# A change to a kernel

A Trainium2 kernel in Tile for eight cores. Each change is traced through the code before it is run; then its result is given, and at the end why.

## The inputs

From the reference program:

~~~python
kernel_name = 'mk_adj_preln_d1_adj_r2_481446'
_drawn_inputs = setup_float32
def setup_float32(seed: int=0):
    np.random.seed(seed)
    _w = jnp.asarray
    def _rec_inputs():
        import jax
        import jax.numpy as jnp
        _gk = jax.random.key(0)
        x = 7.22e-05 + 1 * jax.random.normal(jax.random.fold_in(_gk, 1), (64, 128, 1024), jnp.float32)
        _a = jax.random.bernoulli(jax.random.fold_in(_gk, 2), 0.125, (128, 128))
        _a = jnp.logical_or(_a, jnp.swapaxes(_a, -1, -2))
        _a = jnp.logical_or(_a, jnp.eye(128, dtype=bool))
        _af = _a.astype(jnp.float32)
        _af = _af * jax.random.uniform(jax.random.fold_in(_gk, 3), (128, 128), jnp.float32, 0.05, 0.27663)
        adj = _af
        return (x, adj)
    x, adj = _rec_inputs()
    def _L0_gnn_setup():
        import jax, jax.numpy as jnp
        import numpy as np
        N, B, T = (1024, 16, 128)
        key = jax.random.key(0)
        k1, k2, k3, k4 = jax.random.split(key, 4)
        x = jax.random.normal(k1, (B, T, N), dtype=jnp.float32)
        weight = jax.random.normal(k2, (T, T), dtype=jnp.float32) * (1.0 / np.sqrt(T))
        bias = jax.random.normal(k3, (T,), dtype=jnp.float32) * 0.01
        u = jax.random.uniform(k4, (N * N, 2), dtype=jnp.float32, minval=1e-06, maxval=1.0 - 1e-06)
        gumbel = -jnp.log(-jnp.log(u))
        return {'x': x, 'weight': weight, 'bias': bias, 'gumbel': gumbel}
    _L0_gnn_all = _L0_gnn_setup()
    _L0_gnn_in = {k: v for k, v in _L0_gnn_all.items() if k in ('bias', 'gumbel')}
    del _L0_gnn_all
    return {'x': x, 'adj': adj, 'L0_gnn_bias': _L0_gnn_in['bias'], 'L0_gnn_gumbel': _L0_gnn_in['gumbel']}
def setup_float32(seed=0):
    import zlib
    import numpy as np
    out = dict(_drawn_inputs(seed))
    spreads = {}
    factors = {'L0_gnn_bias': 8.0, 'L0_gnn_gumbel': 3.781}
    for name, (base, spread) in spreads.items():
        noise = np.random.default_rng([zlib.crc32(name.encode()), seed]).standard_normal(out[name].shape)
        drawn = base * np.exp(spread * noise) if base else spread * noise
        out[name] = jnp.asarray(drawn.astype(out[name].dtype))
    for name, factor in factors.items():
        out[name] = (out[name] * factor).astype(out[name].dtype)
    return out
def setup_inputs():
    return {k: jnp.asarray(v).astype(jnp.bfloat16) for k, v in setup_float32(0).items()}
~~~

## The kernel

This version passes the check below.

~~~python
from concourse import mybir
import concourse.bass as bass
from concourse.libnrt import ArmIdentity, get_dma_mask_from_physical
BF = mybir.dt.bfloat16
F32 = mybir.dt.float32
F16 = mybir.dt.float16
OP = mybir.AluOpType
ACT = mybir.ActivationFunctionType
ET = mybir.EngineType
GROUPS = [list(range(8))]
B, T, N, NB, NA = 8, 128, 1024, 8, 4
PACK = 2048.0
ROUND = 1.5 * 2.0 ** 34
def input_shard_spec():
    return {"x": (("core_a", "core_b", "hbm"), None, None)}
def _rank_map():
    table = {}
    for k in range(128):
        arm = ArmIdentity(k, n=128)
        table[arm.logical] = arm.pa
    return table
def kernel(tc, ins, outs):
    nc = tc.nc
    out = outs[0]
    x, wt, bias, gum = ins["x"], ins["adj"], ins["L0_gnn_bias"], ins["L0_gnn_gumbel"]
    phys = _rank_map()
    def pieces(b):
        n = (4, 4, 2, 2, 2, 1, 1, 1)[b]
        return [(i * N // n, (i + 1) * N // n) for i in range(n)]
    def n_sem(bs):
        return sum(len(pieces(b)) for b in bs)
    def links(rs):
        return sum(
            bin(get_dma_mask_from_physical(phys[r].phys, phys[0].phys)).count("1") for r in rs
        )
    ov = out[:, :, :].rearrange("(r b) t n -> b t r n", b=B)
    near_r, far_r, all_r = (1, 4), (4, 8), (1, 8)
    def own(b, lo, hi):
        nc.sync.dma_start(out=out[b][:, lo:hi], in_=xt[b][:, lo:hi])
    def others(oc, sem, slot, b, lo, hi, rr):
        src = slot[:, rr[0] - 1:rr[1] - 1, lo:hi]
        oc.wait_inc(sem, links(range(*rr)), acquire=[src])
        nc.sync.dma_start(out=ov[b][:, rr[0]:rr[1], lo:hi], in_=src)
    def ship(oc, bs, slot, sems, entry):
        for arm in tc.SwitchCoreId([ET.Pool], n=128):
            me = arm.logical % 8
            if me == 0:
                oc.wait_entry_barrier(synchronizes=entry)
                continue
            to = phys[arm.logical - me]
            mask = get_dma_mask_from_physical(arm.pa.phys, to.phys)
            for b in bs:
                for lo, hi in pieces(b):
                    oc.remote_dma(
                        slot(b)[:, me - 1, lo:hi], xt[b][:, lo:hi],
                        remote_sem=sems[b, lo][0 if me < 4 else 1],
                        pid=to.pnc, routing_id=to.rid, dma_engine_mask=mask,
                    )
    keep = tc.sbuf_pool(name="keep", bufs=1)
    keep_p = keep.__enter__()
    psum = tc.psum_pool(name="psum", bufs=4)
    psum_p = psum.__enter__()
    def bank(shape=(128, 512), dt=F32):
        return psum_p.tile(list(shape), dt, name="ps", tag="ps")
    def xbank():
        return psum_p.tile([128, 512], F32, name="px", tag="px")
    xt = [keep_p.tile([128, N], BF, name=f"x{b}") for b in range(B)]
    xw = keep_p.tile([128, NB, B, 128], BF, name="xw")
    wg = [keep_p.tile([128, 8, 256], BF, name=f"wg{q}") for q in range(4)]
    dvg = keep_p.tile([128, 8], F32, name="dvg")
    dbg = keep_p.tile([128, 8, 128], BF, name="dbg")
    bias_s = keep_p.tile([128, 1], BF, name="bias_s")
    bias_f = keep_p.tile([128, 1], F32, name="bias_f")
    wk = [keep_p.tile([128, 256], BF, name=f"wk{q}") for q in range(4)]
    ident = keep_p.tile([128, 128], BF, name="ident")
    ones_b = keep_p.tile([128, 128], BF, name="ones_b")
    recv_a = keep_p.tile([128, NA, 7, N], BF, name="recv_a")
    fin_pool = tc.sbuf_pool(name="fin", bufs=2)
    fin = fin_pool.__enter__()
    pro = tc.sbuf_pool(name="pro", bufs=1)
    pro_p = pro.__enter__()
    def sb(name, shape, dt=BF):
        return pro_p.tile(list(shape), dt, name=name)
    part = sb("part", [128, 8, 128])
    e1 = sb("e1", [128, 8, 128])
    xn_own = sb("xn_own", [128, 128])
    xn = sb("xn", [128, 8, 128])
    dp = sb("dp", [128, 8], F32)
    dvb = sb("dvb", [128, 8])
    dpg = sb("dpg", [128, 8, 8], F32)
    g_own = [sb(f"g_own{q}", [128, 128], F16) for q in range(4)]
    g = [sb(f"g{q}", [128, 8, 128], F16) for q in range(4)]
    w_s = sb("w_s", [128, 128])
    for b in range(B):
        nc.sync.dma_start(out=xt[b][:], in_=x[b])
    nc.sync.dma_start(out=w_s[:], in_=wt[:, :])
    eps_t = sb("eps_t", [128, 1], F32)
    tiny_t = sb("tiny_t", [128, 1], F32)
    warm = sb("warm", [128, 1], F32)
    nc.vector.memset(eps_t[:], 1e-5)
    nc.vector.memset(tiny_t[:], 1e-30)
    nc.scalar.activation(warm[:], eps_t[:], ACT.Abs_reciprocal_sqrt)
    nident = sb("nident", [128, 128])
    big = sb("big", [128, 128])
    unround_t = sb("unround_t", [128, 1], F32)
    nc.vector.memset(unround_t[:], -ROUND / PACK)
    nc.vector.memset(ones_b[:], 1.0)
    def eye(t, v):
        nc.gpsimd.memset(t, 0.0)
        nc.gpsimd.affine_select(
            out=t, in_=t, pattern=[[-1, 128]], compare_op=OP.not_equal,
            fill=v, base=0, channel_multiplier=1,
        )
    with tc.collective(
        replica_groups=GROUPS,
        shared_outs=[e1[:], xn[:], *[t[:] for t in g], *[w[:] for w in wg], dpg[:], recv_a[:]],
        sems=12 + 4 + n_sem(range(NA)),
    ) as cc:
      with tc.manual_schedule(engines={ET.PE, ET.Activation, ET.DVE, ET.Pool}):
        s = cc.sems
        pid = nc.partition_id()
        grow = sb("grow", [128, N, 2])
        gcol = sb("gcol", [128, NB, 128, 2])
        gv = gum[:, :].rearrange("(i j) c -> i (j c)", j=N)
        nc.sync.dma_start(
            out=grow[:].rearrange("p j c -> p (j c)"), in_=gv[bass.ds(pid * 128, 128), :]
        )
        nc.sync.dma_start(
            out=gcol[:].rearrange("p m j c -> p m (j c)"),
            in_=gv.rearrange("(m p) f -> p m f", p=128)[:, :, bass.ds(pid * 256, 256)],
        )
        nc.sync.dma_start(out=bias_s[:], in_=bias[:].rearrange("(p f) -> p f", f=1))
        eye(ident[:], 1.0)
        eye(nident[:], -1.0)
        eye(big[:], PACK)
        h = [sb(f"h{b}", [128, N]) for b in range(B)]
        wb = [sb(f"wb{b}", [128, 128]) for b in range(B)]
        diag = [sb(f"diag{b}", [128, 128]) for b in range(B)]
        spans = ((0, 224), (224, 512), (512, 736), (736, 1024))
        pavg = [bank((128, hi - lo)) for lo, hi in spans]
        negm = sb("negm", [128, B], F32)
        ssq = sb("ssq", [128, B], F32)
        rstd = sb("rstd", [128, B], F32)
        piv = sb("piv", [128, 2, 2], F32)
        stats = sb("stats", [128, 2, 6], F32)
        mv = sb("mv", [128, 2], F32)
        junk_v = sb("junk_v", [128, N])
        junk_a = sb("junk_a", [128, N])
        pend = []
        def xw_mm(b):
            for c in range(2):
                pxw = xbank()
                for mm in range(4):
                    m = c * 4 + mm
                    nc.tensor.matmul(
                        pxw[:, mm * 128:(mm + 1) * 128], h[b][:, m * 128:(m + 1) * 128], wb[b][:],
                        start=True, stop=True,
                    )
                pend.append((b, c, pxw))
        def xw_evac(n, eng=None):
            for _ in range(n):
                b, c, pxw = pend.pop(0)
                o, i = xw[:, c * 4:c * 4 + 4, b, :], pxw[:].rearrange("p (m o) -> p m o", m=4)
                if eng is nc.vector:
                    nc.vector.tensor_copy(o, i)
                else:
                    nc.scalar.copy(o, i)
        def col(t, b):
            return t[:, b:b + 1]
        def scaled(dst, src, b):
            nc.gpsimd.tensor_tensor(dst, src, col(rstd, b).to_broadcast([128, 128]), OP.mult)
        def total(b):
            nc.vector.tensor_scalar(
                junk_v[:], xt[b][:], -1.0 / N, 0.0, OP.mult, OP.add, accum_out=col(negm, b)
            )
        def square(b, shift):
            nc.scalar.activation(
                junk_a[:], xt[b][:], ACT.Square, bias=shift, accum_out=col(ssq, b)
            )
        def relu(b):
            nc.vector.tensor_scalar(h[b][:], xt[b][:], col(negm, b), 0.0, OP.add, OP.max)
        def root(s0, s1):
            nc.scalar.activation(
                rstd[:, s0:s1], ssq[:, s0:s1], ACT.Abs_reciprocal_sqrt, bias=eps_t[:], scale=1.0 / N
            )
        def avg_mm(b):
            for ps, (lo, hi) in zip(pavg, spans):
                nc.tensor.matmul(
                    ps[:], diag[b][:], h[b][:, lo:hi], start=(b == 1), stop=(b == 7)
                )
        d_row = sb("d_row", [128, N], F32)
        def keep_warm(n, src, ps):
            for _ in range(n):
                nc.tensor.matmul(ps[:], ident[:], src, start=True, stop=True)
        keep_warm(12, xt[0][:, 0:512], xbank())
        for b in range(2):
            nc.vector.tensor_scalar(piv[:, 0, b:b + 1], xt[b][:, 0:1], -1.0, None, OP.mult)
            square(b, piv[:, 0, b:b + 1])
            total(b)
            if b == 0:
                nc.gpsimd.tensor_scalar(h[0][:], xt[0][:], negm[:, 0:1], 0.0, OP.add, OP.max)
        nc.vector.tensor_tensor(piv[:, 1, :], piv[:, 0, :], negm[:, 0:2], OP.subtract)
        total(2)
        nc.vector.tensor_tensor(piv[:, 0, :], piv[:, 1, :], piv[:, 1, :], OP.mult)
        relu(1)
        nc.vector.scalar_tensor_tensor(
            ssq[:, 0:2], piv[:, 0, :], -float(N), ssq[:, 0:2], OP.mult, OP.add
        )
        nc.vector.tensor_scalar(ssq[:, 0:2], ssq[:, 0:2], 0.0, None, OP.max)
        total(3)
        square(2, col(negm, 2))
        root(0, 2)
        square(3, col(negm, 3))
        nc.vector.bn_stats(stats[:, 0, :], xt[4][:, 0:512])
        total(5)
        square(5, col(negm, 5))
        nc.vector.bn_stats(stats[:, 1, :], xt[4][:, 512:1024])
        total(6)
        root(2, 4)
        square(6, col(negm, 6))
        nc.vector.bn_aggr(mv[:], stats[:].rearrange("p k f -> p (k f)"))
        relu(2)
        nc.vector.tensor_scalar(col(ssq, 4), mv[:, 1:2], float(N), None, OP.mult)
        nc.vector.tensor_scalar(col(negm, 4), mv[:, 0:1], -1.0, None, OP.mult)
        total(7)
        root(4, 7)
        square(7, col(negm, 7))
        root(7, 8)
        relu(3)
        relu(4)
        relu(5)
        relu(6)
        relu(7)
        nc.vector.tensor_scalar(diag[7][:], ident[:], col(rstd, 7), None, OP.mult)
        for b in range(2):
            scaled(diag[b][:], ident[:], b)
        for b in range(2):
            scaled(wb[b][:], w_s[:], b)
        for b in range(2, 7):
            scaled(diag[b][:], ident[:], b)
        for b in range(2, 5):
            scaled(wb[b][:], w_s[:], b)
        for b in (1, 0):
            avg_mm(b)
        for b in range(2):
            xw_mm(b)
        for b in range(2, 8):
            avg_mm(b)
        pf = part[:].rearrange("p s f -> p (s f)")
        for i, (lo, hi) in enumerate(spans):
            (nc.scalar.copy if i % 2 else nc.vector.tensor_copy)(pf[:, lo:hi], pavg[i][:])
        inc = cc.remote_dma_broadcast_einops(
            e1[:], part[:], remote_sem=s[0], rearrange="R p S f -> S p R f"
        )
        cc.wait_inc(s[0], inc, acquire=[e1[:]])
        nc.gpsimd.tensor_tensor(d_row[:], grow[:, :, 1], grow[:, :, 0], OP.subtract)
        thr_row = sb("thr_row", [128, N], F32)
        pts = []
        for c in range(2):
            pt = bank()
            for mm in range(4):
                m = c * 4 + mm
                o = pt[:, mm * 128:(mm + 1) * 128]
                nc.tensor.matmul(o, gcol[:, m, :, 1], ident[:], start=True, stop=False)
                nc.tensor.matmul(o, gcol[:, m, :, 0], nident[:], start=False, stop=True)
            pts.append(pt)
        xw_evac(4)
        xw_mm(2)
        pa = bank([128, 128])
        for r in range(8):
            nc.tensor.matmul(pa[:], ident[:], e1[:, r, :], start=(r == 0), stop=(r == 7))
        sq = sb("sq", [128, 128])
        nrm = sb("nrm", [128, 128], F32)
        nc.scalar.activation(sq[:], pa[:], ACT.Square)
        pss = bank([128, 128])
        nc.tensor.matmul(pss[:], ones_b[:], sq[:], start=True, stop=True)
        nc.scalar.activation(nrm[:], pss[:], ACT.Abs_reciprocal_sqrt, bias=tiny_t[:])
        nc.vector.scalar_tensor_tensor(xn_own[:], nrm[:], 1.0 / 64e-12, pa[:], OP.min, OP.mult)
        inc = cc.remote_dma_broadcast_einops(
            xn[:], xn_own[:], remote_sem=s[1], repeat="R p f -> S p R f"
        )
        cc.wait_inc(s[1], inc, acquire=[xn[:]])
        nc.gpsimd.tensor_copy(bias_f[:], bias_s[:])
        for b in range(5, 8):
            scaled(wb[b][:], w_s[:], b)
        for c in range(2):
            nc.vector.tensor_tensor(
                thr_row[:, c * 512:(c + 1) * 512], d_row[:, c * 512:(c + 1) * 512], pts[c][:], OP.min
            )
        sl = thr_row[:, bass.ds(pid * 128, 128)]
        nc.vector.scalar_tensor_tensor(sl, ident[:], -1e30, sl, OP.mult, OP.add)
        xw_mm(3)
        xw_evac(2)
        xw_mm(4)
        xw_evac(4)
        nm_row = sb("nm_row", [128, N])
        adj = sb("adj", [128, N])
        nm_col = sb("nm_col", [128, NB, 128], F16)
        cnt = sb("cnt", [128, 6], F32)
        pcs = [bank() for _ in range(2)]
        pks = [bank() for _ in range(2)]
        pns = [xbank() for _ in range(2)]
        for c in range(2):
            nc.tensor.matmul(
                pcs[c][:], xn_own[:],
                xn[:, c * 4:c * 4 + 4, :].rearrange("p r f -> p (r f)"), start=True, stop=True,
            )
        keep_warm(1, h[2][:, 0:512], pks[0])
        for q in range(4):
            o = q % 2 * 256
            sl = slice(q * 256, q * 256 + 256)
            nc.vector.scalar_tensor_tensor(
                nm_row[:, sl], pcs[q // 2][:, o:o + 256], 1.0, thr_row[:, sl],
                OP.mult, OP.is_gt, accum_out=cnt[:, q:q + 1],
            )
        for q in range(4):
            pq = pks[q % 2][:, q // 2 * 128:q // 2 * 128 + 128]
            for c, w in enumerate((nident, big)):
                lo = (q * 2 + c) * 128
                nc.tensor.matmul(pq, w[:], nm_row[:, lo:lo + 128], start=(c == 0), stop=(c == 1))
            nc.scalar.copy(g_own[q][:], pq)
            inc = cc.remote_dma_broadcast_einops(
                g[q][:], g_own[q][:], remote_sem=s[2 + q], repeat="R p f -> S p R f"
            )
            cc.wait_inc(s[2 + q], inc, acquire=[g[q][:]])
            for m in (q * 2, q * 2 + 1):
                nc.tensor.matmul(
                    pns[q // 2][:, m % 4 * 128:m % 4 * 128 + 128],
                    nm_row[:, m * 128:m * 128 + 128], ident[:], start=True, stop=True,
                )
            if q == 2:
                nc.scalar.copy(
                    nm_col[:, 0:4, :], pns[0][:].rearrange("p (m f) -> p m f", m=4)
                )
        nc.scalar.copy(nm_col[:, 4:8, :], pns[1][:].rearrange("p (m f) -> p m f", m=4))
        xw_mm(5)
        xw_evac(2)
        nc.vector.tensor_reduce(cnt[:, 4:5], cnt[:, 0:4], mybir.AxisListType.X, OP.add)
        nc.vector.tensor_scalar(cnt[:, 5:6], cnt[:, 4:5], 1.0, -1e30, OP.is_le, OP.mult)
        for c in range(2):
            sl = slice(c * 512, c * 512 + 512)
            nc.vector.scalar_tensor_tensor(
                adj[:, sl], pcs[c][:], cnt[:, 5:6], d_row[:, sl], OP.add, OP.is_gt
            )
        sent = iter(s[7:12])
        def send_w(q, lo=0, hi=256):
            sem = next(sent)
            inc = cc.remote_dma_broadcast_einops(
                wg[q][:, :, lo:hi], wk[q][:, lo:hi], remote_sem=sem, repeat="R p f -> S p R f"
            )
            cc.wait_inc(sem, inc, acquire=[wg[q][:, :, lo:hi]])
        second = [sb(f"second{q}", [128, 128], F32) for q in range(4)]
        csq = [sb(f"csq{q}", [128, 256]) for q in range(4)]
        def weigh(q, lo, hi):
            nc.vector.tensor_tensor(
                wk[q][:, lo:hi], csq[q][:, lo:hi], adj[:, q * 256 + lo:q * 256 + hi], OP.mult
            )
        for q in range(4):
            pc = bank((128, 128))
            for r in range(8):
                nc.tensor.matmul(
                    pc[:], nm_col[:, r, :], g[q][:, r, :], start=(r == 0), stop=(r == 7)
                )
            first_m = sb(f"first{q}", [128, 128], F32)
            nc.vector.tensor_scalar(second[q][:], pc[:], PACK / 4, ROUND, OP.add, OP.add)
            if q in (1, 3):
                weigh(q - 1, 128, 256)
            nc.vector.scalar_tensor_tensor(
                first_m[:], second[q][:], ROUND, pc[:], OP.subtract, OP.subtract
            )
            if q in (1, 3):
                weigh(q - 1, 0, 128)
            if q == 1:
                send_w(0)
            if q == 2:
                weigh(1, 0, 256)
                send_w(1, 0, 128)
            nc.scalar.activation(
                csq[q][:, 128:256], second[q][:], ACT.Square, bias=unround_t[:], scale=1.0 / PACK
            )
            nc.scalar.activation(csq[q][:, 0:128], first_m[:], ACT.Square)
        weigh(3, 128, 256)
        weigh(3, 0, 128)
        xw_mm(6)
        xw_mm(7)
        pd = bank([128, 8])
        for k in range(NB):
            nc.tensor.matmul(
                pd[:, k:k + 1], wk[k // 2][:, (k % 2) * 128:(k % 2) * 128 + 128], ones_b[:, 0:1],
                start=True, stop=True,
            )
        nc.vector.tensor_copy(dp[:], pd[:])
        inc = cc.remote_dma_broadcast_einops(dpg[:], dp[:], remote_sem=s[6], repeat="R p f -> S p R f")
        cc.wait_inc(s[6], inc, acquire=[dpg[:]])
        send_w(1, 128, 256)
        for q in range(2, 4):
            send_w(q)
        keep_warm(4, nm_row[:, 0:512], bank())
        xw_evac(3)
        dd = sb("dd", [128, 4, 8], F32)
        nc.vector.tensor_reduce(
            dd[:, 0, :], dpg[:].rearrange("p r k -> p k r"), mybir.AxisListType.X, OP.add
        )
        nc.vector.tensor_scalar(dd[:, 1, :], dd[:, 0, :], 1.0, None, OP.max)
        nc.scalar.activation(dd[:, 2, :], dd[:, 1, :], ACT.Abs_reciprocal_sqrt)
        nc.vector.tensor_scalar(dd[:, 3, :], dd[:, 0, :], 1.0, None, OP.min)
        nc.vector.tensor_tensor(dvg[:], dd[:, 2, :], dd[:, 3, :], OP.mult)
        nc.vector.tensor_tensor(dvb[:], dd[:, 2, :], dd[:, 3, :], OP.mult)
        nc.gpsimd.tensor_tensor(
            xw[:, 7, 0], xw[:, 7, 0], dvg[:, 7:8].to_broadcast([128, 128]), OP.mult
        )
        for m in range(5):
            nc.vector.tensor_scalar(xw[:, m, 0], xw[:, m, 0], dvg[:, m:m + 1], None, OP.mult)
        for m in range(5, NB - 1):
            nc.scalar.activation(xw[:, m, 0], xw[:, m, 0], ACT.Copy, scale=dvg[:, m:m + 1])
        def part_mm(po, b, lo, hi, ms=range(8)):
            for q in range(lo // 256, hi // 256):
                for m in ms:
                    nc.tensor.matmul(
                        po[:, q * 256 - lo:q * 256 - lo + 256],
                        xw[:, m, b, :], wg[q][:, m, :],
                        start=(m == ms[0]), stop=(m == ms[-1]),
                    )
        def finish(po, b, lo, hi):
            tmp = fin.tile([128, 512], F32, name="tmp")
            nc.vector.tensor_tensor(
                tmp[:, 0:hi - lo], po[:, 0:hi - lo],
                dbg[:, lo // 128:hi // 128, :].rearrange("p r f -> p (r f)"), OP.mult,
            )
            xs = xt[b][:, lo:hi]
            nc.vector.scalar_tensor_tensor(xs, tmp[:, 0:hi - lo], bias_f[:], xs, OP.add, OP.add)
        def cuts(b):
            n = 256 if b < 2 else 512
            return [(lo, lo + n) for lo in range(0, N, n)]
        first = [(0, q * 256, q * 256 + 256) for q in range(4)]
        banks = {}
        dbb = [bank() for _ in range(2)]
        def spread(r0, r1):
            c = r0 // 4
            for r in range(r0, r1):
                nc.tensor.matmul(
                    dbb[c][:, (r - c * 4) * 128:(r - c * 4 + 1) * 128],
                    dvb[:, r:r + 1].to_broadcast([128, 128]), ident[:], start=True, stop=True,
                )
            o = (r0 - c * 4) * 128
            nc.scalar.copy(
                dbg[:, r0:r1, :].rearrange("p r f -> p (r f)"), dbb[c][:, o:o + (r1 - r0) * 128]
            )
        spread(0, 2)
        for i, p in enumerate(first):
            banks[p] = bank() if i < 2 else xbank()
            part_mm(banks[p], *p, ms=(0, 5, 1, 7, 2, 6, 3, 4) if i == 0 else range(8))
            finish(banks[p], *p)
            if i == 0:
                spread(2, 4)
                spread(4, 8)
                xw_evac(1)
        for b0, b1 in ((1, 2), (2, 4), (4, 8)):
            for m in range(NB):
                v = xw[:, m, b0:b1].rearrange("p b o -> p (b o)")
                nc.scalar.activation(v, v, ACT.Copy, scale=dvg[:, m:m + 1])
        for b in range(1, B):
            for i, (lo, hi) in enumerate(cuts(b)):
                po = bank() if i % 2 else xbank()
                part_mm(po, b, lo, hi)
                finish(po, b, lo, hi)
      it = iter(cc.sems[12:])
      sems = {
          (b, lo): [next(it), next(it)] if b == 0 else [next(it)] * 2
          for b in range(NA) for lo, _ in pieces(b)
      }
      ship(cc, range(NA), lambda b: recv_a[:, b], sems, [recv_a[:]])
      with tc.If(pid == 0):
          ps = pieces(0)
          own(0, *ps[0])
          for i, p in enumerate(ps):
              others(cc, sems[0, p[0]][0], recv_a[:, 0], 0, *p, near_r)
              if i < 3:
                  own(0, *ps[i + 1])
              others(cc, sems[0, p[0]][1], recv_a[:, 0], 0, *p, far_r)
          for b in range(1, NA):
              for lo, hi in pieces(b):
                  own(b, lo, hi)
                  others(cc, sems[b, lo][0], recv_a[:, b], b, lo, hi, all_r)
    pro.__exit__(None, None, None)
    rpool = tc.sbuf_pool(name="rpool", bufs=1)
    rp = rpool.__enter__()
    recv_b = rp.tile([128, B - NA, 7, N], BF, name="recv_b")
    rest = range(NA, B)
    with tc.collective(replica_groups=GROUPS, shared_outs=[recv_b[:]], sems=n_sem(rest), stream="out") as oc:
        it = iter(oc.sems)
        sems = {(b, lo): [next(it)] * 2 for b in rest for lo, _ in pieces(b)}
        ship(oc, rest, lambda b: recv_b[:, b - NA], sems, [recv_b[:]])
        with tc.If(pid == 0):
            for b in rest:
                for lo, hi in pieces(b):
                    own(b, lo, hi)
                    others(oc, sems[b, lo][0], recv_b[:, b - NA], b, lo, hi, all_r)
    rpool.__exit__(None, None, None)
    fin_pool.__exit__(None, None, None)
    psum.__exit__(None, None, None)
    keep.__exit__(None, None, None)
~~~

## The check

Each version is built for the chip and then run in the instruction-level simulator with its race detector on. The run must end, and the outputs must be finite and agree with the reference within bounds. A version can fail by a data race, a semaphore race, a deadlock, NaN or inf, wrong values, a read of memory that it has not written, or a refusal by the build. The simulator fills memory that was never written with NaN and refuses most reads of bytes that still belong to an earlier tile. Tile gives a tile its slot at its first write; tiles of one tag take their slots in the order in which the code first writes them, while other ready work may be reordered; a deadlock over slots is found when the kernel is built.

## Change 1, to the kernel above

~~~diff
--- before.py
+++ after.py
@@ -68,10 +68,10 @@
     xw = keep_p.tile([128, NB, B, 128], BF, name="xw")
     wg = [keep_p.tile([128, 8, 256], BF, name=f"wg{q}") for q in range(4)]
     dvg = keep_p.tile([128, 8], F32, name="dvg")
-    dbg = keep_p.tile([128, 8, 128], BF, name="dbg")
+    dbg = keep_p.tile([128, N], BF, name="dbg")
     bias_s = keep_p.tile([128, 1], BF, name="bias_s")
     bias_f = keep_p.tile([128, 1], F32, name="bias_f")
-    wk = [keep_p.tile([128, 256], BF, name=f"wk{q}") for q in range(4)]
+    wk = keep_p.tile([128, N], BF, name="wk")
     ident = keep_p.tile([128, 128], BF, name="ident")
     ones_b = keep_p.tile([128, 128], BF, name="ones_b")
     recv_a = keep_p.tile([128, NA, 7, N], BF, name="recv_a")
@@ -81,15 +81,16 @@
     pro_p = pro.__enter__()
     def sb(name, shape, dt=BF):
         return pro_p.tile(list(shape), dt, name=name)
-    part = sb("part", [128, 8, 128])
-    e1 = sb("e1", [128, 8, 128])
+    part = sb("part", [128, 2, 8, 64])
+    e1 = sb("e1", [128, 2, 8, 64])
     xn_own = sb("xn_own", [128, 128])
-    xn = sb("xn", [128, 8, 128])
+    xn = sb("xn", [128, 2, 8, 64])
     dp = sb("dp", [128, 8], F32)
     dvb = sb("dvb", [128, 8])
     dpg = sb("dpg", [128, 8, 8], F32)
-    g_own = [sb(f"g_own{q}", [128, 128], F16) for q in range(4)]
-    g = [sb(f"g{q}", [128, 8, 128], F16) for q in range(4)]
+    pack = ((0, 128), (256, 128), (512, 128), (768, 64), (896, 64))
+    g_own = [sb(f"g_own{lo}", [128, n], F16) for lo, n in pack]
+    g = [sb(f"g{lo}", [128, 8, n], F16) for lo, n in pack]
     w_s = sb("w_s", [128, 128])
     for b in range(B):
         nc.sync.dma_start(out=xt[b][:], in_=x[b])
@@ -114,7 +115,7 @@
     with tc.collective(
         replica_groups=GROUPS,
         shared_outs=[e1[:], xn[:], *[t[:] for t in g], *[w[:] for w in wg], dpg[:], recv_a[:]],
-        sems=12 + 4 + n_sem(range(NA)),
+        sems=15 + 4 + n_sem(range(NA)),
     ) as cc:
       with tc.manual_schedule(engines={ET.PE, ET.Activation, ET.DVE, ET.Pool}):
         s = cc.sems
@@ -122,13 +123,17 @@
         grow = sb("grow", [128, N, 2])
         gcol = sb("gcol", [128, NB, 128, 2])
         gv = gum[:, :].rearrange("(i j) c -> i (j c)", j=N)
-        nc.sync.dma_start(
-            out=grow[:].rearrange("p j c -> p (j c)"), in_=gv[bass.ds(pid * 128, 128), :]
-        )
-        nc.sync.dma_start(
-            out=gcol[:].rearrange("p m j c -> p m (j c)"),
-            in_=gv.rearrange("(m p) f -> p m f", p=128)[:, :, bass.ds(pid * 256, 256)],
-        )
+        gt = gv.rearrange("(m p) f -> p m f", p=128)
+        for i in range(2):
+            nc.sync.dma_start(
+                out=grow[i * 64:i * 64 + 64].rearrange("p j c -> p (j c)"),
+                in_=gv[i * 512:i * 512 + 512][bass.ds(pid * 64, 64), :],
+            )
+        for i in range(2):
+            nc.sync.dma_start(
+                out=gcol[:, :, i * 64:i * 64 + 64, :].rearrange("p m j c -> p m (j c)"),
+                in_=gt[:, :, i * 1024:i * 1024 + 1024][:, :, bass.ds(pid * 128, 128)],
+            )
         nc.sync.dma_start(out=bias_s[:], in_=bias[:].rearrange("(p f) -> p f", f=1))
         eye(ident[:], 1.0)
         eye(nident[:], -1.0)
@@ -147,13 +152,15 @@
         junk_v = sb("junk_v", [128, N])
         junk_a = sb("junk_a", [128, N])
         pend = []
+        def owned(t, r):
+            return t[:].rearrange("p (h r i) -> p h r i", h=2, r=8)[:, :, r, :]
         def xw_mm(b):
             for c in range(2):
                 pxw = xbank()
                 for mm in range(4):
                     m = c * 4 + mm
                     nc.tensor.matmul(
-                        pxw[:, mm * 128:(mm + 1) * 128], h[b][:, m * 128:(m + 1) * 128], wb[b][:],
+                        pxw[:, mm * 128:(mm + 1) * 128], owned(h[b], m), wb[b][:],
                         start=True, stop=True,
                     )
                 pend.append((b, c, pxw))
@@ -246,14 +253,16 @@
             xw_mm(b)
         for b in range(2, 8):
             avg_mm(b)
-        pf = part[:].rearrange("p s f -> p (s f)")
+        pf = part[:].rearrange("p h s f -> p (h s f)")
         for i, (lo, hi) in enumerate(spans):
             (nc.scalar.copy if i % 2 else nc.vector.tensor_copy)(pf[:, lo:hi], pavg[i][:])
-        inc = cc.remote_dma_broadcast_einops(
-            e1[:], part[:], remote_sem=s[0], rearrange="R p S f -> S p R f"
-        )
-        cc.wait_inc(s[0], inc, acquire=[e1[:]])
-        nc.gpsimd.tensor_tensor(d_row[:], grow[:, :, 1], grow[:, :, 0], OP.subtract)
+            if i % 2:
+                c = i // 2
+                inc = cc.remote_dma_broadcast_einops(
+                    e1[:, c], part[:, c], remote_sem=s[c], rearrange="R p S f -> S p R f"
+                )
+                cc.wait_inc(s[c], inc, acquire=[e1[:, c]])
+        nc.vector.tensor_tensor(d_row[:], grow[:, :, 1], grow[:, :, 0], OP.subtract)
         thr_row = sb("thr_row", [128, N], F32)
         pts = []
         for c in range(2):
@@ -264,35 +273,38 @@
                 nc.tensor.matmul(o, gcol[:, m, :, 1], ident[:], start=True, stop=False)
                 nc.tensor.matmul(o, gcol[:, m, :, 0], nident[:], start=False, stop=True)
             pts.append(pt)
-        xw_evac(4)
-        xw_mm(2)
-        pa = bank([128, 128])
-        for r in range(8):
-            nc.tensor.matmul(pa[:], ident[:], e1[:, r, :], start=(r == 0), stop=(r == 7))
-        sq = sb("sq", [128, 128])
-        nrm = sb("nrm", [128, 128], F32)
-        nc.scalar.activation(sq[:], pa[:], ACT.Square)
-        pss = bank([128, 128])
-        nc.tensor.matmul(pss[:], ones_b[:], sq[:], start=True, stop=True)
-        nc.scalar.activation(nrm[:], pss[:], ACT.Abs_reciprocal_sqrt, bias=tiny_t[:])
-        nc.vector.scalar_tensor_tensor(xn_own[:], nrm[:], 1.0 / 64e-12, pa[:], OP.min, OP.mult)
-        inc = cc.remote_dma_broadcast_einops(
-            xn[:], xn_own[:], remote_sem=s[1], repeat="R p f -> S p R f"
-        )
-        cc.wait_inc(s[1], inc, acquire=[xn[:]])
+        xw_evac(2)
+        def threshold(c):
+            sl = slice(c * 512, c * 512 + 512)
+            nc.vector.tensor_tensor(thr_row[:, sl], d_row[:, sl], pts[c][:], OP.min)
+            ps = slice(c * 64, c * 64 + 64)
+            own = thr_row[ps, sl][:, bass.ds(pid * 64, 64)]
+            nc.vector.scalar_tensor_tensor(own, ident[ps, ps], -1e30, own, OP.mult, OP.add)
+        threshold(0)
+        sq = sb("sq", [128, 2, 64])
+        nrm = sb("nrm", [128, 2, 64], F32)
+        pas = [bank((128, 128)) for _ in range(2)]
+        for c in range(2):
+            pa, pss = pas[c][:, 0:64], pas[c][:, 64:128]
+            for r in range(8):
+                nc.tensor.matmul(pa, ident[:], e1[:, c, r, :], start=(r == 0), stop=(r == 7))
+            nc.scalar.activation(sq[:, c], pa, ACT.Square)
+            nc.tensor.matmul(pss, ones_b[:], sq[:, c], start=True, stop=True)
+            nc.scalar.activation(nrm[:, c], pss, ACT.Abs_reciprocal_sqrt, bias=tiny_t[:])
+            mine = xn_own[:, c * 64:c * 64 + 64]
+            nc.vector.scalar_tensor_tensor(mine, nrm[:, c], 1.0 / 64e-12, pa, OP.min, OP.mult)
+            inc = cc.remote_dma_broadcast_einops(
+                xn[:, c], mine, remote_sem=s[2 + c], repeat="R p f -> S p R f"
+            )
+            cc.wait_inc(s[2 + c], inc, acquire=[xn[:, c]])
+        threshold(1)
         nc.gpsimd.tensor_copy(bias_f[:], bias_s[:])
         for b in range(5, 8):
             scaled(wb[b][:], w_s[:], b)
-        for c in range(2):
-            nc.vector.tensor_tensor(
-                thr_row[:, c * 512:(c + 1) * 512], d_row[:, c * 512:(c + 1) * 512], pts[c][:], OP.min
-            )
-        sl = thr_row[:, bass.ds(pid * 128, 128)]
-        nc.vector.scalar_tensor_tensor(sl, ident[:], -1e30, sl, OP.mult, OP.add)
+        xw_mm(2)
+        xw_evac(2)
         xw_mm(3)
         xw_evac(2)
-        xw_mm(4)
-        xw_evac(4)
         nm_row = sb("nm_row", [128, N])
         adj = sb("adj", [128, N])
         nm_col = sb("nm_col", [128, NB, 128], F16)
@@ -300,40 +312,46 @@
         pcs = [bank() for _ in range(2)]
         pks = [bank() for _ in range(2)]
         pns = [xbank() for _ in range(2)]
-        for c in range(2):
+        def send_g(j):
+            lo, n = pack[j]
+            pq = pks[j % 2][:, j // 2 * 128:j // 2 * 128 + n]
+            for c, w in enumerate((nident, big)):
+                nc.tensor.matmul(
+                    pq, w[:], nm_row[:, lo + c * n:lo + c * n + n], start=(c == 0), stop=(c == 1)
+                )
+            nc.scalar.copy(g_own[j][:], pq)
+            inc = cc.remote_dma_broadcast_einops(
+                g[j][:], g_own[j][:], remote_sem=s[4 + j], repeat="R p f -> S p R f"
+            )
+            cc.wait_inc(s[4 + j], inc, acquire=[g[j][:]])
+        def turn(c):
+            for r in range(4):
+                nc.tensor.matmul(
+                    pns[c][:, r * 128:r * 128 + 128], owned(nm_row, c * 4 + r), ident[:],
+                    start=True, stop=True,
+                )
+            o, i = nm_col[:, c * 4:c * 4 + 4, :], pns[c][:].rearrange("p (m f) -> p m f", m=4)
+            (nc.vector.tensor_copy if c else nc.scalar.copy)(o, i)
+        def cos_mm(c):
             nc.tensor.matmul(
-                pcs[c][:], xn_own[:],
-                xn[:, c * 4:c * 4 + 4, :].rearrange("p r f -> p (r f)"), start=True, stop=True,
-            )
-        keep_warm(1, h[2][:, 0:512], pks[0])
+                pcs[c][:], xn_own[:], xn[:, c].rearrange("p r f -> p (r f)"), start=True, stop=True
+            )
         for q in range(4):
             o = q % 2 * 256
             sl = slice(q * 256, q * 256 + 256)
+            if q == 0:
+                cos_mm(0)
             nc.vector.scalar_tensor_tensor(
                 nm_row[:, sl], pcs[q // 2][:, o:o + 256], 1.0, thr_row[:, sl],
                 OP.mult, OP.is_gt, accum_out=cnt[:, q:q + 1],
             )
-        for q in range(4):
-            pq = pks[q % 2][:, q // 2 * 128:q // 2 * 128 + 128]
-            for c, w in enumerate((nident, big)):
-                lo = (q * 2 + c) * 128
-                nc.tensor.matmul(pq, w[:], nm_row[:, lo:lo + 128], start=(c == 0), stop=(c == 1))
-            nc.scalar.copy(g_own[q][:], pq)
-            inc = cc.remote_dma_broadcast_einops(
-                g[q][:], g_own[q][:], remote_sem=s[2 + q], repeat="R p f -> S p R f"
-            )
-            cc.wait_inc(s[2 + q], inc, acquire=[g[q][:]])
-            for m in (q * 2, q * 2 + 1):
-                nc.tensor.matmul(
-                    pns[q // 2][:, m % 4 * 128:m % 4 * 128 + 128],
-                    nm_row[:, m * 128:m * 128 + 128], ident[:], start=True, stop=True,
-                )
-            if q == 2:
-                nc.scalar.copy(
-                    nm_col[:, 0:4, :], pns[0][:].rearrange("p (m f) -> p m f", m=4)
-                )
-        nc.scalar.copy(nm_col[:, 4:8, :], pns[1][:].rearrange("p (m f) -> p m f", m=4))
-        xw_mm(5)
+            send_g(q)
+            if q == 0:
+                cos_mm(1)
+        turn(0)
+        turn(1)
+        send_g(4)
+        xw_mm(4)
         xw_evac(2)
         nc.vector.tensor_reduce(cnt[:, 4:5], cnt[:, 0:4], mybir.AxisListType.X, OP.add)
         nc.vector.tensor_scalar(cnt[:, 5:6], cnt[:, 4:5], 1.0, -1e30, OP.is_le, OP.mult)
@@ -342,67 +360,63 @@
             nc.vector.scalar_tensor_tensor(
                 adj[:, sl], pcs[c][:], cnt[:, 5:6], d_row[:, sl], OP.add, OP.is_gt
             )
-        sent = iter(s[7:12])
+        sent = iter(s[10:15])
         def send_w(q, lo=0, hi=256):
             sem = next(sent)
             inc = cc.remote_dma_broadcast_einops(
-                wg[q][:, :, lo:hi], wk[q][:, lo:hi], remote_sem=sem, repeat="R p f -> S p R f"
+                wg[q][:, :, lo:hi], wk[:, q * 256 + lo:q * 256 + hi], remote_sem=sem, repeat="R p f -> S p R f"
             )
             cc.wait_inc(sem, inc, acquire=[wg[q][:, :, lo:hi]])
-        second = [sb(f"second{q}", [128, 128], F32) for q in range(4)]
-        csq = [sb(f"csq{q}", [128, 256]) for q in range(4)]
-        def weigh(q, lo, hi):
-            nc.vector.tensor_tensor(
-                wk[q][:, lo:hi], csq[q][:, lo:hi], adj[:, q * 256 + lo:q * 256 + hi], OP.mult
-            )
-        for q in range(4):
-            pc = bank((128, 128))
+        csq = sb("csq", [128, N])
+        def weigh(lo, hi):
+            nc.vector.tensor_tensor(wk[:, lo:hi], csq[:, lo:hi], adj[:, lo:hi], OP.mult)
+        for j, (lo, n) in enumerate(pack):
+            pc = bank((128, 128))[:, 0:n]
             for r in range(8):
                 nc.tensor.matmul(
-                    pc[:], nm_col[:, r, :], g[q][:, r, :], start=(r == 0), stop=(r == 7)
+                    pc, nm_col[:, r, :], g[j][:, r, :], start=(r == 0), stop=(r == 7)
                 )
-            first_m = sb(f"first{q}", [128, 128], F32)
-            nc.vector.tensor_scalar(second[q][:], pc[:], PACK / 4, ROUND, OP.add, OP.add)
-            if q in (1, 3):
-                weigh(q - 1, 128, 256)
+            second, first_m = sb(f"second{j}", [128, n], F32), sb(f"first{j}", [128, n], F32)
+            plo, pn = pack[j - 1]
+            nc.vector.tensor_scalar(second[:], pc, PACK / 4, ROUND, OP.add, OP.add)
+            if j:
+                weigh(plo + pn, plo + 2 * pn)
             nc.vector.scalar_tensor_tensor(
-                first_m[:], second[q][:], ROUND, pc[:], OP.subtract, OP.subtract
-            )
-            if q in (1, 3):
-                weigh(q - 1, 0, 128)
-            if q == 1:
+                first_m[:], second[:], ROUND, pc, OP.subtract, OP.subtract
+            )
+            if j:
+                weigh(plo, plo + pn)
+            if j == 1:
                 send_w(0)
-            if q == 2:
-                weigh(1, 0, 256)
+            if j == 2:
                 send_w(1, 0, 128)
             nc.scalar.activation(
-                csq[q][:, 128:256], second[q][:], ACT.Square, bias=unround_t[:], scale=1.0 / PACK
-            )
-            nc.scalar.activation(csq[q][:, 0:128], first_m[:], ACT.Square)
-        weigh(3, 128, 256)
-        weigh(3, 0, 128)
+                csq[:, lo + n:lo + 2 * n], second[:], ACT.Square, bias=unround_t[:], scale=1.0 / PACK
+            )
+            nc.scalar.activation(csq[:, lo:lo + n], first_m[:], ACT.Square)
+        weigh(lo + n, lo + 2 * n)
+        weigh(lo, lo + n)
+        xw_mm(5)
         xw_mm(6)
-        xw_mm(7)
         pd = bank([128, 8])
         for k in range(NB):
             nc.tensor.matmul(
-                pd[:, k:k + 1], wk[k // 2][:, (k % 2) * 128:(k % 2) * 128 + 128], ones_b[:, 0:1],
+                pd[:, k:k + 1], owned(wk, k), ones_b[:, 0:1],
                 start=True, stop=True,
             )
         nc.vector.tensor_copy(dp[:], pd[:])
-        inc = cc.remote_dma_broadcast_einops(dpg[:], dp[:], remote_sem=s[6], repeat="R p f -> S p R f")
-        cc.wait_inc(s[6], inc, acquire=[dpg[:]])
+        inc = cc.remote_dma_broadcast_einops(dpg[:], dp[:], remote_sem=s[9], repeat="R p f -> S p R f")
+        cc.wait_inc(s[9], inc, acquire=[dpg[:]])
         send_w(1, 128, 256)
         for q in range(2, 4):
             send_w(q)
         keep_warm(4, nm_row[:, 0:512], bank())
-        xw_evac(3)
+        xw_evac(1)
         dd = sb("dd", [128, 4, 8], F32)
         nc.vector.tensor_reduce(
             dd[:, 0, :], dpg[:].rearrange("p r k -> p k r"), mybir.AxisListType.X, OP.add
         )
-        nc.vector.tensor_scalar(dd[:, 1, :], dd[:, 0, :], 1.0, None, OP.max)
-        nc.scalar.activation(dd[:, 2, :], dd[:, 1, :], ACT.Abs_reciprocal_sqrt)
+        nc.scalar.activation(dd[:, 2, :], dd[:, 0, :], ACT.Abs_reciprocal_sqrt, bias=tiny_t[:])
         nc.vector.tensor_scalar(dd[:, 3, :], dd[:, 0, :], 1.0, None, OP.min)
         nc.vector.tensor_tensor(dvg[:], dd[:, 2, :], dd[:, 3, :], OP.mult)
         nc.vector.tensor_tensor(dvb[:], dd[:, 2, :], dd[:, 3, :], OP.mult)
@@ -425,7 +439,7 @@
             tmp = fin.tile([128, 512], F32, name="tmp")
             nc.vector.tensor_tensor(
                 tmp[:, 0:hi - lo], po[:, 0:hi - lo],
-                dbg[:, lo // 128:hi // 128, :].rearrange("p r f -> p (r f)"), OP.mult,
+                dbg[:, lo:hi], OP.mult,
             )
             xs = xt[b][:, lo:hi]
             nc.vector.scalar_tensor_tensor(xs, tmp[:, 0:hi - lo], bias_f[:], xs, OP.add, OP.add)
@@ -435,26 +449,25 @@
         first = [(0, q * 256, q * 256 + 256) for q in range(4)]
         banks = {}
         dbb = [bank() for _ in range(2)]
-        def spread(r0, r1):
-            c = r0 // 4
-            for r in range(r0, r1):
+        def spread(q):
+            c, r0 = q // 2, q % 2 * 4
+            for r in range(r0, r0 + 4):
                 nc.tensor.matmul(
-                    dbb[c][:, (r - c * 4) * 128:(r - c * 4 + 1) * 128],
-                    dvb[:, r:r + 1].to_broadcast([128, 128]), ident[:], start=True, stop=True,
+                    dbb[c][:, r * 64:r * 64 + 64], dvb[:, r:r + 1].to_broadcast([128, 128]),
+                    ident[:, c * 64:c * 64 + 64], start=True, stop=True,
                 )
-            o = (r0 - c * 4) * 128
-            nc.scalar.copy(
-                dbg[:, r0:r1, :].rearrange("p r f -> p (r f)"), dbb[c][:, o:o + (r1 - r0) * 128]
-            )
-        spread(0, 2)
+            nc.scalar.copy(dbg[:, q * 256:q * 256 + 256], dbb[c][:, r0 * 64:r0 * 64 + 256])
+        spread(0)
         for i, p in enumerate(first):
             banks[p] = bank() if i < 2 else xbank()
             part_mm(banks[p], *p, ms=(0, 5, 1, 7, 2, 6, 3, 4) if i == 0 else range(8))
             finish(banks[p], *p)
             if i == 0:
-                spread(2, 4)
-                spread(4, 8)
-                xw_evac(1)
+                for q in range(1, 4):
+                    spread(q)
+                xw_evac(3)
+                xw_mm(7)
+                xw_evac(2)
         for b0, b1 in ((1, 2), (2, 4), (4, 8)):
             for m in range(NB):
                 v = xw[:, m, b0:b1].rearrange("p b o -> p (b o)")
@@ -464,7 +477,7 @@
                 po = bank() if i % 2 else xbank()
                 part_mm(po, b, lo, hi)
                 finish(po, b, lo, hi)
-      it = iter(cc.sems[12:])
+      it = iter(cc.sems[15:])
       sems = {
           (b, lo): [next(it), next(it)] if b == 0 else [next(it)] * 2
           for b in range(NA) for lo, _ in pieces(b)
~~~

### Trace

1. The hunks in the diff's order.
 - `dbg` and `wk` become flat `[128, N]`.
 - `part`, `e1` and `xn` become `[128, 2, 8, 64]`; `pack` gives five pieces for `g_own` and `g`.
 - The first 12 semaphores become 15, and `cc.sems[12:]` becomes `cc.sems[15:]`.
 - `grow` and `gcol` load in two halves of 64 rows or columns.
 - `owned(t, r)` picks 64+64 columns and is used in `xw_mm`.
 - `e1` is sent in two halves on `s[0]` and `s[1]`; `d_row` moves from Pool to DVE.
 - `xw_evac(4)`, `xw_mm(2)` after `pts` becomes `xw_evac(2)`; `threshold`, `pas` and a split `xn` send on `s[2]`, `s[3]` are new.
 - `xw_mm(2)`, `xw_evac(2)`, `xw_mm(3)`, `xw_evac(2)` follow; `xw_mm(4)`, `xw_evac(4)` leave that place.
 - `send_g`, `turn` and `cos_mm` replace the former loops; then `xw_mm(4)`, `xw_evac(2)`.
 - `csq` and `wk` are flat, with five `pc` trips; then `xw_mm(5)`, `xw_mm(6)`.
 - `xw_evac(1)` replaces `xw_evac(3)`; `dd` loses its max.
 - `spread(q)` copies quarters; `xw_evac(3)`, `xw_mm(7)`, `xw_evac(2)` sit inside trip i == 0.

2. Ownership. Core pid owns `pid*64..+64` and `512+pid*64..+64`. `grow` half i reads `gv[i*512:...]` at `pid*64`, 64 rows. `gcol` half i takes `i*1024 + pid*128`, width 128, which is 64 columns of 2 values. The natural column order is (h, r, i), so `owned(t, r)` is the set of core r. `pf` stays in natural order, so `part[:, c, S]` is the half c that core S owns. Indices agree.

3. Is `part[:, 0]` complete at its send? It covers columns 0..511, which spans 0 and 1 fill; the send follows the copy of i == 1. For c = 1, spans 2 and 3 cover 512..1023. Closed.

4. Semaphores: `s[0..1]` for e1, `s[2..3]` for xn, `s[4..8]` for the five g pieces, `s[9]` for dpg, `s[10..14]` for five `send_w` calls: `send_w(0)`, `(1,0,128)`, `(1,128,256)`, `(2)`, `(3)`. That is 15, each used once, and the rest start at 15.

5. `threshold(1)` operands: `ident[64:128, 64:128]` and `thr_row[64:128, 512+pid*64..]` both start at partition 64, so the two SBUF inputs share a quadrant, which is what the Trainium skill's VectorE page asks. Rows 64..127 of a core are its second half. The diagonal lands correctly.

6. `pack` with `send_g`: j=0 reads 0..255 after q=0 wrote it; j=3 reads 768..895 after q=3; j=4 reads 896..1023. In the `pc` loop, at j=1 `weigh(128,256)` and `weigh(0,128)` precede `send_w(0)`; at j=2 `weigh(384,512)` and `weigh(256,384)` precede `send_w(1,0,128)`. j=0 does no weighing. In order.

7. Tag `ps`, four slots: `pavg` 4; then `pts` 2 and `pas` 2; then `pcs[0]`, `pks[0]`, `pcs[1]`, `pks[1]` in write order, after both thresholds and both `mine` writes. `pc` follows the adj reads and the `g_own` copies. Each older user finishes earlier in the code. No cycle here.

8. Tag `px`, four slots, with the list `pend` run by hand. Is there a slot for each first write?
 - The `keep_warm` bank is released on PE. `xw_mm(0)`, `xw_mm(1)`: pend = b0c0, b0c1, b1c0, b1c1, all 4 slots.
 - `xw_evac(2)`: b1c0, b1c1 remain. Formerly `xw_evac(4)` left none.
 - `xw_mm(2)`: 4 held. `xw_evac(2)`: b2 remains.
 - `xw_mm(3)`: 4 held. `xw_evac(2)`: b3 remains.
 - `pns`: two slots, 4 held; `turn(0)` and `turn(1)` copy both out, which frees them.
 - `xw_mm(4)`: takes these two, 4 held. `xw_evac(2)`: b4c0, b4c1 remain.
 - `xw_mm(5)`: takes b3's slots, 4 held: b4c0, b4c1, b5c0, b5c1.
 - `xw_mm(6)`: needs two more slots, and no `xw_evac` lies between.

9. What frees b4's banks? On Activation, after the csq squares, comes `xw_evac(1)`, which copies b4c0. It needs only `xw_mm(4)`, so it can run although it is written after `pd`. That gives b6c0 its slot. b6c1 needs b4c1, whose copy is the first of `xw_evac(3)`, inside trip i == 0 after `spread(3)`.

10. What stands before that copy on Activation? `nc.scalar.activation(dd[:, 2, :], dd[:, 0, :], ...)` reads `dd[:, 0, :]`, reduced from `dpg`, which waits for every core's `dp`, copied from `pd`. The `pd` matmuls follow `xw_mm(6)` on PE. PE is stopped at the first write of b6c1. So PE waits for Activation's copy of b4c1, Activation waits for `dd`, and `dd` waits for PE. The `spread` copies before it also need PE matmuls that follow.

11. Could reordering break the cycle? The code is under `tc.manual_schedule(engines={ET.PE, ET.Activation, ET.DVE, ET.Pool})`, which names PE and Activation, so their order is read as the written one. Nothing printed moves the b4c1 copy ahead of `dd`.

12. A count as cross-check: `xw_evac` calls total 2+2+2+2+1+3+2 = 14, while eight `xw_mm` calls append 16. Two tiles, b7c0 and b7c1, are never copied, so `xw[:, m, 7]` would be scaled in place without ever being written. The former calls, 4+2+4+2+3+1, gave 16. This second fault needs the run to get past the first.

13. Remaining places: `spread(q)` writes 64 columns per r and copies 256 to `dbg[:, q*256:...]`, matching the (h, r, i) order; quarter 0 comes before `finish` of the first piece, and the others before its second. In `dd`, a zero degree gives the factor min(0,1) = 0. Both hold.

14. Weighing: the remapping is consistent. The `px` tag is one evacuation pair short from `xw_evac(2)` onward; at `xw_mm(6)` that closes a PE–Activation cycle over slots on every schedule keeping the written order, and it would be found at build time. The unwritten `xw[:, :, 7]` ranks behind it. The forecast is a deadlock.

Verdict before the run: it deadlocks (chance of passing: 3 in 100).

### Result

The version was refused by the build.

~~~text
AssertionError: matmul: the stationary operand (lhsT) lowers to [[1024, 128], [512, 2], [1, 64]], which must be a [K, M] pattern with exactly one free dimension (got 3 dims including the partition dim); slice or rearrange lhsT so its free dims merge (the compiler back end: "RHS AP can only have one free dimension")
~~~

## Trying a fix

The message gives the stationary operand as [[1024, 128], [512, 2], [1, 64]]: 128 rows of 1024 elements, then two runs of 64, 512 apart. That is owned(h[b], m) in xw_mm, two free dims where lhsT may have one. The change's owned() brought it; owned(nm_row, c * 4 + r) in turn and owned(wk, k) before dp repeat it. A repair must keep the ownership of 64+64 nodes. Two matmuls with 64 contiguous columns each, into output partitions 0..63 and 64..127, do so without rewriting layouts that sends also use. Behind it stands the trace's slot cycle of steps 8 to 11 and the 14 copies for 16 tiles of step 12; xw_evac(2) between xw_mm(5) and xw_mm(6) supplies both.

~~~diff
--- before.py
+++ after.py
@@ -153,6 +153,10 @@
         junk_a = sb("junk_a", [128, N])
         pend = []
-        def owned(t, r):
-            return t[:].rearrange("p (h r i) -> p h r i", h=2, r=8)[:, :, r, :]
+        def owned_mm(o, t, r, rhs):
+            for i in range(2):
+                lo = i * 512 + r * 64
+                nc.tensor.matmul(
+                    o[i * 64:i * 64 + 64, :], t[:, lo:lo + 64], rhs, start=True, stop=True
+                )
         def xw_mm(b):
             for c in range(2):
@@ -160,8 +164,5 @@
                 for mm in range(4):
                     m = c * 4 + mm
-                    nc.tensor.matmul(
-                        pxw[:, mm * 128:(mm + 1) * 128], owned(h[b], m), wb[b][:],
-                        start=True, stop=True,
-                    )
+                    owned_mm(pxw[:, mm * 128:(mm + 1) * 128], h[b], m, wb[b][:])
                 pend.append((b, c, pxw))
         def xw_evac(n, eng=None):
@@ -327,8 +328,5 @@
         def turn(c):
             for r in range(4):
-                nc.tensor.matmul(
-                    pns[c][:, r * 128:r * 128 + 128], owned(nm_row, c * 4 + r), ident[:],
-                    start=True, stop=True,
-                )
+                owned_mm(pns[c][:, r * 128:r * 128 + 128], nm_row, c * 4 + r, ident[:])
             o, i = nm_col[:, c * 4:c * 4 + 4, :], pns[c][:].rearrange("p (m f) -> p m f", m=4)
             (nc.vector.tensor_copy if c else nc.scalar.copy)(o, i)
@@ -398,11 +396,9 @@
         weigh(lo, lo + n)
         xw_mm(5)
+        xw_evac(2)
         xw_mm(6)
         pd = bank([128, 8])
         for k in range(NB):
-            nc.tensor.matmul(
-                pd[:, k:k + 1], owned(wk, k), ones_b[:, 0:1],
-                start=True, stop=True,
-            )
+            owned_mm(pd[:, k:k + 1], wk, k, ones_b[:, 0:1])
         nc.vector.tensor_copy(dp[:], pd[:])
         inc = cc.remote_dma_broadcast_einops(dpg[:], dp[:], remote_sem=s[9], repeat="R p f -> S p R f")
~~~

All three stationary operands become 64 contiguous columns, and the halves land on the partitions that the old order named. The copies now total 2+2+2+2+2+1+3+2 = 16, and b4's banks are free before xw_mm(6) without waiting for dd. The new risk is an output that starts at partition 64, which must select column tile 64; the Trainium skill's TensorE page allows that. Another fault hidden by the early refusal remains possible, but the index checks favour a pass. Chance of passing: 77 in 100.

The patched version passed the check.

The run confirms the split operands and the added `xw_evac(2)` together, though neither was tested alone, and the patched version was not run on a chip. The patch cures the fault and keeps the change; it gives up the single 128-column matmul per owned set. The cause's "layouts that sends also use" holds for `wk` alone: `h` and `nm_row` are no source of a send. That the operand "is owned(h[b], m)" rests on code order, since all three patterns match.

## Why change 1 failed

The rule comes from the message: a matmul's stationary operand must be `[K, M]` with exactly one free dimension. Two free dims, the inner one of step 1, merge only when the outer step equals the inner run's length.

In `owned(t, r)` the index h keeps its step of 8*64 = 512 once r is fixed, while i runs over 64 elements. The two runs therefore cannot merge, whatever r is.

Before the change each of these stationary operands was a plain slice of 128 adjacent columns, such as `h[b][:, m * 128:(m + 1) * 128]`. Core r owned adjacent nodes then, so no strided view was needed.

For the slot order the rule is that each tile's first write needs a slot whose release does not wait on that write. The former `xw_evac(4)` and `xw_evac(2)` calls left at most four `px` tiles uncopied, so `xw_mm(6)` and `xw_mm(7)` found their slots. No run showed this second fault by itself.

On a chip. The build refuses this version, so no program exists and nothing reaches a chip.

The trace in hindsight. Step 2 stopped short. Its indices are right, but it took `owned(t, r)` as "the set of core r" and closed with "Indices agree", checking which columns were picked but not whether TensorE accepts the pattern as a stationary operand. Step 13 visited only `spread` and `dd` as the remaining places, and step 14 then said "the remapping is consistent" with the operand patterns still unchecked. The earlier kernel's plain column slices were a hint to look there.

Steps 8 to 10 and step 12 recount correctly: 14 copies against 16 tiles, and b6c1 waiting on b4c1. That slot cycle is a plausible second fault, but it was not run, because the assertion on the operand came first. The patched version does not have it: the added `xw_evac(2)` between `xw_mm(5)` and `xw_mm(6)` copies b4's two tiles ahead of `dd` and brings the count to 16. Step 14 ranked the deadlock first without having checked operand legality.

To carry over. When a change redistributes columns so that a matmul's stationary operand becomes a strided view, write its steps and counts out: it must merge into one free dimension. Do this before weighing slot or order faults, which come later.
